# A change to a kernel

A Trainium2 kernel in raw Bass for eight cores. Each change is traced through the code before it is run; then its result is given, and at the end why.

## The inputs

From the reference program:

~~~python
kernel_name = 'mk_xattn_seq_d4_seqx_r8_eb9bf3'
~~~

The reference program's inputs, by name, type and shape, before any split over the cores:

~~~text
x: float32 [8, 100, 256]
ctx_1024: float32 [8, 1444, 128]
pos_1xS: int32 [1, 100]
mask_BxS2_bk0: bool [8, 1444]
mask_BxS_ik0: int32 [8, 100]
L0_xattn_ln_q_g: float32 [256]
L0_xattn_ln_q_b: float32 [256]
L0_xattn_Wq: float32 [256, 1024]
L0_xattn_Wkv: float32 [128, 2048]
L0_xattn_Wo: float32 [1024, 256]
L0_xattn_attn_gate: float32 [1]
L0_xattn_ln_ff_g: float32 [256]
L0_xattn_ln_ff_b: float32 [256]
L0_xattn_W1: float32 [256, 1024]
L0_xattn_W2: float32 [1024, 256]
L0_xattn_ff_gate: float32 [1]
L1_xattn_ln_in_w: float32 [256]
L1_xattn_ln_post_attn_w: float32 [256]
L1_xattn_ln_post_cross_w: float32 [256]
L1_xattn_v_qkv: float32 [256, 768]
L1_xattn_l_qkv: float32 [256, 768]
L1_xattn_v_dense: float32 [256, 256]
L1_xattn_l_dense: float32 [256, 256]
L1_xattn_cq_w: float32 [256, 128]
L1_xattn_ckv_w: float32 [128, 256]
L1_xattn_cdense_w: float32 [128, 256]
L1_xattn_v_gate: float32 [256, 688]
L1_xattn_v_up: float32 [256, 688]
L1_xattn_v_down: float32 [688, 256]
L1_xattn_l_gate: float32 [256, 688]
L1_xattn_l_up: float32 [256, 688]
L1_xattn_l_down: float32 [688, 256]
L2_xattn_W_mem: float32 [256, 128]
L2_xattn_W_gate: float32 [256, 512]
L2_xattn_b_gate: float32 [256]
L2_xattn_norm_w: float32 [256]
L3_xattn_W_mem: float32 [256, 128]
L3_xattn_W_gate: float32 [256, 512]
L3_xattn_b_gate: float32 [256]
L3_xattn_norm_w: float32 [256]
~~~

## The kernel

This version passes the check below. Parts that the changes do not touch are left out, as marked.

~~~python
import numpy as np
import concourse.bass as bass
from concourse import mybir
from contextlib import ExitStack
FP32 = mybir.dt.float32
FP32R = mybir.dt.float32r
U8 = mybir.dt.uint8
I32 = mybir.dt.int32
ALU = mybir.AluOpType
ACT = mybir.ActivationFunctionType
AX = mybir.AxisListType
CORES = 8
P = 128
S, D = 100, 256
C = D // P
SK, DM = 1444, 128
HEADS = 16
DH0 = 64
F0 = HEADS * DH0
M0 = F0 // P
HD1, CHD1 = 16, 8
FF1 = 688
FC1 = -(-FF1 // P)
BIG = 3.0e38
CAUSAL = 1.0e30
FMAX = 3.4e38
CHUNKS, FULL = 12, 10
TAIL = (SK - FULL * P) // 2
assert FULL * P + 2 * TAIL == SK
PIECES = [(0, 512), (512, 1024), (1024, SK)]
NP = len(PIECES)
def chunk_rows(c):
    return P if c < FULL else TAIL
def chunk_start(c):
    return c * P if c < FULL else FULL * P + (c - FULL) * TAIL
UNITS0 = [[P] * 4, [P] * 3, [P] * 3, [P, P, HEADS * S - 12 * P]]
QUADS = 4
ROUNDS = HEADS // QUADS
HQ = P // QUADS
EARLY = (3, 2, 6)
RING = 3
TILES1 = ROUNDS * CHUNKS
CVW = 2 * HQ - 2 * CHD1
AHEAD1 = CHUNKS + 3
RING1 = 4
MAX_ROW = 3 * CHD1
QP = 4
def head_at(n):
    return 2 * n if n < HEADS // 2 else 2 * n - HEADS + 1
GU = [[0, 1, 2], [3, 4], [5]]
VEC = {n: k for k, n in enumerate(
    ["ln_q_g", "ln_q_b", "ln_ff_g", "ln_ff_b", "ln_in", "ln_cross", "ln_post", "n2", "n3", "b2", "b3"])}
SIGNS = 2 * len(VEC)
NVEC = SIGNS + 3 + ROUNDS
VAR_BANK = [1, 1, 1, 1, 7, 4, 4]
TOKEN_COL = {2: 0, 5: 1}
def build_layers(nc, ins, out, kparts):
    ctx = ExitStack()
    with ctx:
        def sb(name, shape, dt=FP32):
            return ctx.enter_context(nc.sbuf_tensor(name, shape, dt))
        def sem(name):
            return ctx.enter_context(nc.semaphore(name))
        x = sb("x", [P, C, S])
        xc = sb("xc", [P, C, S])
        xn = sb("xn", [P, C, S])
# ... lines 67 to 100 left out
        early = sb("early", [P, 10240])
        wqkv = sb("wqkv", [P, 2, C, 3 * D])
        wdn1 = sb("wdn1", [P, 2, C, D])
        wcqs = sb("wcqs", [P, C, ROUNDS, P])
        wck = sb("wck", [P, DM])
        wcv = sb("wcv", [P, DM])
        wcd = sb("wcd", [P, D])
        wmem = sb("wmem", [P, 2, C, DM])
        wmemT = sb("wmemT", [P, 2, D])
        wgate = sb("wgate", [P, 2, 4, D])
        ps = ctx.enter_context(nc.psum_tensor("ps", [P, 8, 512], FP32))
        thi, tlo = split[:, 0:SK], split[:, SK:2 * SK]
        nhi, nlo = (split[:, 2 * SK + n * CHUNKS * DM:2 * SK + (n + 1) * CHUNKS * DM]
                    .rearrange("p (c d) -> p c d", c=CHUNKS) for n in range(2))
        kraw = early[:, 0:ROUNDS * SK].rearrange("p (r k) -> p r k", r=ROUNDS)
        kst = split[:, 0:ROUNDS * SK].rearrange("p (r k) -> p r k", r=ROUNDS)
        khi, klo = bias[:, :].bitcast(FP32R), outT[:, 0:SK].bitcast(FP32R)
        qhi, qlo = qr[:, 0, :], qr[:, 1, :]
        qz = qr[:, 0, :].rearrange("p (r g q) -> p r g q", r=ROUNDS, g=QUADS)
        pthi, ptlo = pt[:, :, 0, :], pt[:, :, 1, :]
        mask_u8 = wide[:, 6, 0:SK // 4].bitcast(U8)
        wq = early[:, 0:2048].rearrange("p (c n) -> p c n", c=C)
        wk0 = early[:, 2048:3072].rearrange("p (c n) -> p c n", c=M0)
        wv0 = early[:, 3072:4096]
        wo = early[:, 4096:6144].rearrange("p (c n) -> p c n", c=M0)
# ... lines 126 to 148 left out
        rot = flat[:, 6300:6300 + P]
# ... lines 150 to 165 left out
        fused = flat[:, 600:800].rearrange("p (c t) -> p c t", c=C)
        diag1 = diag[0:S, 0, 0:S]
        def vcol(name, c):
            return vec[:, 2 * VEC[name] + c:2 * VEC[name] + c + 1]
        token_of = vec[0:S, SIGNS:SIGNS + 1]
        q_lo_rows, q_sign = (vec[:, SIGNS + n:SIGNS + n + 1] for n in range(1, 3))
        def round_rows(r):
            return vec[:, SIGNS + 3 + r:SIGNS + 4 + r]
        load = {n: sem(f"load_{n}") for n in [
            "x", "consts", "pos", "ctxT", "wq", "wk0", "mask", "ctx", "wv0", "wo", "w12", "qkv", "rot", "d1", "l1att", "kparts", "kst",
            "mem", "gate", "gu", "down"]}
        consts = sem("consts")
        mean_mm, centred, squared, var_mm = sem("mean_mm"), sem("centred"), sem("squared"), sem("var_mm")
        std_ok, norm_step, norm_ok = sem("std_ok"), sem("norm_step"), sem("norm_ok")
        tok_std, tok_ok, gfold = sem("tok_std"), sem("tok_ok"), sem("gfold")
        gates_ok, pos_ok, cossin_mm, cossin_ok, vm_ok = (
            sem(n) for n in ("gates_ok", "pos_ok", "cossin_mm", "cossin_ok", "vm_ok"))
        DENSE = ["q0", "o0", "f1", "f2", "qk", "rt", "vt", "d1", "cq", "cd", "gu", "dn",
                 "qm2", "qm3", "mc2", "mc3", "g2", "g3"]
        mm = {n: sem(f"{n}_mm") for n in DENSE}
        ev = {n: sem(f"{n}_ev") for n in DENSE if n not in ("rt", "cq", "gu", "mc2", "mc3")}
        xe_l = sem("xe_l")
        ATT = ["q_mm", "q_hi", "q_lo", "t_hi", "t_lo", "n_hi", "n_lo", "bias", "s_mm", "s_neg", "nmax", "p_exp", "rden",
               "diag", "t_mm", "pt_hi", "pt_lo", "pv_mm", "rb_mm", "rb_sb", "o_ev", "c_mm", "c_ev"]
        A0 = {n: sem(f"a0_{n}") for n in ATT}
        A1 = {n: sem(f"a1_{n}") for n in ["q_z", "q_p", "s_mm", "smax", "nmax", "neg_t", "st_mm", "p_exp", "pv_mm",
                                          "pv_cp", "u_ok", "den_mm", "o_ev", "made"]}
        k_mm, k_hi, k_fin, k_st, cv_mm, cv_ok = (sem(n) for n in ("k_mm", "k_hi", "k_fin", "k_st", "cv_mm", "cv_ok"))
        rope, kbd_ok, kbd_p, sa_s, sa_x, sa_den, sa_e, sa_t, sa_pt, sa_pv, sa_rec, sa_rb = (
            sem(n) for n in ("rope", "kbd_ok", "kbd_p", "sa_s", "sa_x", "sa_den", "sa_e", "sa_t", "sa_pt", "sa_pv",
                             "sa_rec", "sa_rb"))
        sa_made, fold_mm, fold_ok = sem("sa_made"), sem("fold_mm"), sem("fold_ok")
        gu_silu, gu_h, gu_v = sem("gu_silu"), sem("gu_h"), sem("gu_v")
        AM = {l: {n: sem(f"a{l}_{n}") for n in ["s_mm", "nmax", "p_exp", "diag", "t_mm", "pt_a", "pt_v",
                                                "pv_mm", "rb_mm", "rb_sb", "o_ev"]} for l in (2, 3)}
        fuse = sem("fuse")
        stored = sem("stored")
        def wait(eng, s, n):
            if n > 0:
                eng.wait_ge(s, n)
        def unit_index(g, u):
            return sum(len(x_) for x_ in UNITS0[:g]) + u
        def unit_col(g, u):
            return P * unit_index(g, u)
        def slot0(g, u):
            return 4 * (g % 2) + u
        def plan0(k):
            if k == len(UNITS0) - 1:
                return []
            pieces = [(k + 1, u, j) for u in range(len(UNITS0[k + 1])) for j in range(NP)]
            n = len(pieces)
            first = 4 if k == 0 else 0
            return [(m * 8 // n if m >= first else -1, it) for m, it in enumerate(pieces)]
        EXPS = [4, 8, 9, 10]
        EXP_LAG = 1
        RDEN0, RB0 = 1, 8
        def piece1(n):
            return n // (QUADS * NP), n // NP % QUADS, n % NP
        STEPS1 = TILES1 // 2
        def pieces_by(t):
            return min(ROUNDS * QUADS * NP, AHEAD1 + t + 1 + min(3, max(t, 0) // 4))
        def pieces1(t):
            return range(pieces_by(t - 1), pieces_by(t))
        NEG_STEP = {}
# ... lines 230 to 234 left out
        def _(sp):
            def ld(dst, src, s):
                sp.dma_start(dst, src).then_inc(load[s], 16)
            ld(x[:, :, :], ins["xT"], "x")
            ld(vec[:, :], ins["vec"], "consts")
# ... lines 240 to 263 left out
            ld(wcd[:, :], ins["wcd"], "l1att")
            for l in range(2):
                ld(wmem[:, l, :, :], ins["wmem"][l], "mem")
                ld(wmemT[:, l, :], ins["wmemT"][l], "mem")
                ld(wgate[:, l, :, :], ins["wgate"][l], "gate")
            sp.wait_ge(A0["t_mm"], len(UNITS0) * CHUNKS)
            ld(rot, ins["rot"], "rot")
            ld(causal, ins["causal"], "rot")
            ld(densel, ins["densel"], "rot")
            sp.wait_ge(mm["o0"], 1)
            for g in range(QUADS):
                ld(kraw[HQ * g + 3 * CHD1:HQ * (g + 1), :, :],
                   ins["kpad"].rearrange("d (r k) -> d r k", r=ROUNDS), "kst")
            sp.wait_ge(k_hi, NP)
            sp.dma_start(kparts[0], khi.bitcast(FP32)).then_inc(load["kparts"], 16)
            sp.wait_ge(k_fin, NP)
            sp.dma_start(kparts[1], klo.bitcast(FP32)).then_inc(load["kparts"], 16)
            sp.wait_ge(load["kparts"], 32)
            for g in range(QUADS):
                for n, part in enumerate((0, 1, 0)):
                    row = HQ * g + n * CHD1
                    ld(kraw[row:row + CHD1, :, :],
                       kparts[part].rearrange("(g r d) k -> g d r k", g=QUADS, r=ROUNDS)[g], "kst")
            sp.wait_ge(mm["f2"], 1)
            sp.wait_ge(k_st, ROUNDS)
            for g in range(2):
                for e in range(2):
                    ld(wgu[:, g, e, :, :], ins["gu"][g, e], "gu")
            for e in range(2):
                ld(wdown[:, e, 0:FC1 - 1, :],
                   ins["down"][e, 0:(FC1 - 1) * P, :].rearrange("(c p) n -> p c n", p=P), "down")
                ld(wdown[0:FF1 % P, e, FC1 - 1, :], ins["down"][e, (FC1 - 1) * P:FF1, :], "down")
            sp.wait_ge(norm_ok, 2 * 4)
            sp.dma_start(out, x[:, :, :]).then_inc(stored, 16)
            sp.wait_ge(stored, 16)
        @block.tensor
        def _(pe):
            def mean(n):
                if n == 0:
                    pe.wait_ge(load["x"], 16)
                    pe.wait_ge(consts, 1)
                else:
                    pe.wait_ge(ev["o0"], 1)
                for c in range(C):
                    last = pe.matmul(ps[:, 0, 0:S], avg[:, :], x[:, c, :], start=c == 0, stop=c == C - 1)
                last.then_inc(mean_mm, 1)
            def var(n):
                pe.wait_ge(squared, n + 1)
                for c in range(C):
                    last = pe.matmul(ps[:, VAR_BANK[n], 0:S], avg[:, :], xn[:, c, :], start=c == 0, stop=c == C - 1)
                if n in TOKEN_COL:
                    for c in range(C):
                        last = pe.matmul(ps[0:S, VAR_BANK[n], P:P + 1], xn[:, c, :], avg[:, 0:1],
                                         start=c == 0, stop=c == C - 1)
                last.then_inc(var_mm, 1)
            def dense(dst, ops):
                for n, (w, v) in enumerate(ops):
                    last = pe.matmul(dst, w, v, start=n == 0, stop=n == len(ops) - 1)
                return last
            def k_piece(j):
                k0, k1 = PIECES[j]
                if j == 0:
                    pe.wait_ge(load["l1att"], 64)
                wait(pe, k_fin, j - 1)
                pe.matmul(ps[:, 6 + j % 2, 0:k1 - k0], wck[:, :], rawT[:, k0:k1], start=True, stop=True).then_inc(k_mm, 1)
            def cv_tile(t):
                if t < 2:
                    pe.wait_ge(k_fin, NP - t)
                else:
                    pe.wait_ge(cv_ok, t - 1)
                for c in range(4 * t, 4 * t + 4):
                    last = pe.matmul(ps[0:chunk_rows(c), 6 + t % 2, (c % 4) * DM:(c % 4 + 1) * DM],
                                     rawT[:, chunk_start(c):chunk_start(c) + chunk_rows(c)], wcv[:, :],
                                     start=True, stop=True)
                last.then_inc(cv_mm, 1)
            def keep_warm(n, bank):
                for _ in range(n):
                    pe.matmul(ps[:, bank, :], qlo[:, 0:P], qlo[:, 0:512], start=True, stop=True)
            def start_clock(n):
                for _ in range(n):
                    pe.matmul(ps[:, 7, 0:P], avg[:, :], ones[:, :], start=True, stop=True)
            pe.wait_ge(consts, 2)
            start_clock(EARLY[0])
            mean(0)
# ... lines 348 to 381 left out
            def t0_tile(k, c):
                tt = k * CHUNKS + c
                if c == 0:
                    pe.wait_ge(a["p_exp"], unit_index(k, len(UNITS0[k]) - 1) + 1)
                wait(pe, a["pt_lo"], tt - RING + 1)
                for u, rows in enumerate(UNITS0[k]):
                    last = pe.transpose(ps[0:chunk_rows(c), 3 + tt % RING, u * P:u * P + rows],
                                        wide[0:rows, slot0(k, u), chunk_start(c):chunk_start(c) + chunk_rows(c)],
                                        ident[0:rows, 0:rows])
                last.then_inc(a["t_mm"], 1)
            def pv0_tile(k, c):
                tt, kr, w = k * CHUNKS + c, chunk_rows(c), sum(UNITS0[k])
                if c == 0:
                    pe.wait_ge(a["n_lo"], 1)
                    wait(pe, a["o_ev"], k)
                pe.wait_ge(a["pt_lo"], tt + 1)
                for i, (lh, rh) in enumerate([(nhi, pthi), (nhi, ptlo), (nlo, pthi)]):
                    last = pe.matmul(ps[:, 6, 0:w], lh[0:kr, c, :], rh[0:kr, tt % RING, 0:w],
                                     start=c == 0 and i == 0, stop=c == CHUNKS - 1 and i == 2)
                last.then_inc(a["pv_mm"], 1)
            def rb0(k):
                pe.wait_ge(a["diag"], k + 1)
                wait(pe, a["rb_sb"], k)
                if k == 0:
                    pe.wait_ge(cossin_ok, 1)
                for u, rows in enumerate(UNITS0[k]):
                    last = pe.matmul(ps[:, 7, u * P:u * P + rows], ones[0:rows, :], diag[0:rows, u, 0:rows],
                                     start=True, stop=True)
                last.then_inc(a["rb_mm"], 1)
            def c0_heads(ns):
                for n in ns:
                    h = head_at(n)
                    r, p_ = DH0 * (h % 2), h // 2
                    last = pe.matmul(ps[r:r + DH0, p_ // 4, (p_ % 4) * S:(p_ % 4 + 1) * S],
                                     wv0[:, h * DH0:(h + 1) * DH0], outT[:, n * S:(n + 1) * S], start=True, stop=True)
                return last
# ... lines 418 to 473 left out
            def experts(w, c0, c1):
                return [(w[:, e, c, c0:c1], xe[:, e, c, :]) for e in range(2) for c in range(C)]
# ... lines 476 to 490 left out
            for m in range(4):
                last = pe.matmul(ps[:, 4, m * S:(m + 1) * S], rot, qk[:, m, :], start=True, stop=True)
            last.then_inc(mm["rt"], 1)
            cv_tile(1)
            cv_tile(2)
            pe.wait_ge(rope, 3)
            for n in range(4):
                pe.wait_ge(kbd_ok if n < 2 else kbd_p, n % 2 + 1)
                pe.matmul(ps[0:S, n, 0:4 * S], qk[:, n // 2, :], kbd[:, 4 * n:4 * n + 4, :], start=False, stop=True)\
                  .then_inc(sa_s, 1)
            pe.wait_ge(load["mem"], 64)
            pe.wait_ge(load["gate"], 32)
            pe.wait_ge(cv_ok, 4)
            for l in range(2):
                for c in range(C):
# ... lines 506 to 530 left out
            pe.wait_ge(xe_l, 2)
            pe.wait_ge(load["d1"], 32)
            for m in range(C):
                last = dense(ps[:, 2 + m, 0:S], experts(wdn1, m * P, (m + 1) * P))
            last.then_inc(mm["d1"], 1)
            keep_warm(2, 4)
            pe.wait_ge(gfold, C)
            pe.wait_ge(ev["d1"], 1)
            for r in range(ROUNDS):
                last = dense(ps[:, 0, r * S:(r + 1) * S], [(wcqs[:, c, r, :], x[:, c, :]) for c in range(C)])
                if r == 1:
                    var(3)
            last.then_inc(mm["cq"], 1)
            b = A1
            def s1_piece(n):
                r, g, j = piece1(n)
                k0, k1 = PIECES[j]
                if n == 0:
                    pe.wait_ge(b["q_z"], 1)
                elif j == 0 and g == 0:
                    pe.wait_ge(b["q_p"], 3 + r)
                if j == 0 and g == 0:
                    pe.wait_ge(k_st, r + 1)
                wait(pe, b["smax"], n - NP + 1)
                pe.matmul(ps[0:S, j, 0:k1 - k0], qz[:, r, g, :], kst[:, r, k0:k1], start=True, stop=True)\
                  .then_inc(b["s_mm"], 1)
            def neg1(r):
                pe.wait_ge(b["nmax"], r + 1)
                if r == 0:
                    pe.wait_ge(fold_ok, 2)
                pe.transpose(ps[:, 7, P:P + S], negs[:, r, :], ident[0:S, 0:S]).then_inc(b["neg_t"], 1)
            def st1_tile(t):
                r, c = divmod(t, CHUNKS)
                kr, ks = chunk_rows(c), chunk_start(c)
                if c == 0:
                    pe.wait_ge(b["q_z"], r + 2)
                wait(pe, b["p_exp"], t - RING + 1)
                pe.matmul(ps[0:kr, 3 + t % RING, 0:QUADS * S], kst[:, r, ks:ks + kr],
                          qz[:, r, :, :].rearrange("p g q -> p (g q)"), start=True, stop=True).then_inc(b["st_mm"], 1)
            def pv1_tile(t):
                r, c = divmod(t, CHUNKS)
                kr, w = chunk_rows(c), HQ // 2 * (r // 2)
                if t == 0:
                    pe.wait_ge(cv_ok, 4)
                    pe.wait_ge(b["made"], 1)
                if c == 0:
# ... lines 577 to 582 left out
            def den1(r):
                pe.wait_ge(b["pv_cp"], r + 1)
                pe.matmul(ps[:, 7, 0:S], densel[:, r, :], csum[:, r, :], start=r == 0, stop=r == ROUNDS - 1)\
                  .then_inc(b["den_mm"], 1)
# ... lines 587 to 620 left out
            def gu_batch(i):
                for g in range(2):
                    for m in GU[i]:
                        rows = min(P, FF1 - m * P)
                        k = (m - GU[i][0]) * S
                        last = dense(ps[0:rows, 2 * i + g, k:k + S],
                                     [(wgu[:, g, e, c, m * P:m * P + rows], xe[:, e, c, :])
                                      for e in range(2) for c in range(C)])
                    last.then_inc(mm["gu"], 1)
            def down_batch(i):
                pe.wait_ge(gu_v, i + 1)
                for c in GU[i]:
                    rows = min(P, FF1 - c * P)
                    for m in range(C):
                        for e in range(2):
                            last = pe.matmul(ps[:, 6 + m, 0:S], wdown[0:rows, e, c, m * P:(m + 1) * P],
                                             hexp[0:rows, e, c, :], start=c == 0 and e == 0,
                                             stop=c == FC1 - 1 and e == 1)
                return last
# ... lines 640 to 645 left out
            for l in (2, 3):
# ... lines 647 to 656 left out
                def gate_x(m):
                    for n in range(C):
                        pe.matmul(ps[:, 5 + 2 * m, 0:S], wgate[:, l - 2, n, m * P:(m + 1) * P], x[:, n, :],
                                  start=n == 0, stop=False)
# ... lines 661 to 671 left out
                def transposes(j):
                    pe.wait_ge(a_["p_exp"], j + 1)
                    for c in range(4 * j, 4 * j + 4):
                        kr, ks = chunk_rows(c), chunk_start(c)
                        bank = 3 + j if j < 2 else 2 if c < FULL else 1
                        last = pe.transpose(ps[0:kr, bank, (c % 4) * S:(c % 4 + 1) * S], probs[:, ks:ks + kr],
                                            ident[0:S, 0:S])
                    last.then_inc(a_["t_mm"], 1)
                def pv(c0, c1):
                    for c in range(c0, c1):
                        kr = chunk_rows(c)
                        last = pe.matmul(ps[:, 6, 0:S], rawn[0:kr, c, :], ptm[0:kr, c * S:(c + 1) * S],
                                         start=c == 0, stop=c == CHUNKS - 1)
                    return last
# ... lines 686 to 701 left out
                for m in range(C):
                    pe.matmul(ps[:, 5 + 2 * m, 0:S], wgate[:, l - 2, 2, m * P:(m + 1) * P], oT, start=False, stop=True)\
                      .then_inc(mm[f"g{l}"], 1)
                for c in range(C):
                    last = pe.matmul(ps[:, 1, c * S:(c + 1) * S], wmemT[:, l - 2, c * P:(c + 1) * P], oT,
                                     start=True, stop=True)
                last.then_inc(mm[f"mc{l}"], 1)
            var(6)
        @block.scalar
        def _(act):
            tables = [0]
            def table(func):
                act.activation(warm[:, tables[0]:tables[0] + 1], eps5[:, 0:1], func)
                tables[0] += 1
            def norm(n, then, centre=False, piece=None, token=None):
                if centre:
                    act.wait_ge(centred, n + 1)
                    src = xc
                else:
                    if n == 2:
                        act.wait_ge(ev["f2"], 1)
                    elif n == 3:
                        act.wait_ge(ev["d1"], 1)
                    elif n == 4:
                        act.wait_ge(ev["cd"], 1)
                    src = x
                if n < 5:
                    act.activation(xn[:, :, :], src[:, :, :], ACT.Square).then_inc(squared, 1)
                if piece is not None:
                    k_hi_piece(piece)
                act.wait_ge(var_mm, n + 1)
                act.activation(rstd[:, :], ps[:, VAR_BANK[n], 0:S], ACT.Sqrt, bias=(eps5 if centre else eps6)[:, 0:1])\
                   .then_inc(std_ok, 1)
                if token is not None:
                    act.activation(rtok[0:S, token:token + 1], ps[0:S, VAR_BANK[n], P:P + 1], ACT.Sqrt,
                                   bias=eps6[0:S, 0:1]).then_inc(tok_std, 1)
                if then is not None:
                    table(then)
            def k_hi_piece(j):
                k0, k1 = PIECES[j]
                act.wait_ge(k_mm, j + 1)
                act.activation(khi[:, k0:k1], ps[:, 6 + j % 2, 0:k1 - k0], ACT.Copy).then_inc(k_hi, 1)
            def k_stack(r):
                if r == 0:
                    act.wait_ge(load["kst"], 16 * 4 * QUADS)
                act.activation(kst[:, r, :], kraw[:, r, :], ACT.Copy).then_inc(k_st, 1)
            def cv_out(t):
                act.wait_ge(cv_mm, t + 1)
                if t == 0:
                    act.wait_ge(A1["made"], 1)
                n = HQ // 2
                for k, (rows, c0, c1) in enumerate([(P, 0, 4)] if t < 2 else [(P, 0, 2), (TAIL, 2, 4)]):
                    bank = ps[0:rows, 6 + t % 2, :].rearrange("p (c g s d) -> p c g s d", c=4, g=QUADS, s=2)
                    for side in range(2):
                        last = act.activation(cvx[0:rows, 4 * t + c0:4 * t + c1, :, side * HQ:side * HQ + n],
                                              bank[:, c0:c1, :, side, :], ACT.Copy)
                    last.then_inc(cv_ok, 1)
            act.wait_ge(consts, 1)
            table(ACT.Sqrt)
            norm(0, ACT.Exp, centre=True)
            act.wait_ge(load["consts"], 32)
            act.activation(tgate[:, :], tgate[:, :], ACT.Tanh).then_inc(gates_ok, 1)
            for half in range(2):
                act.wait_ge(mm["q0"], half + 1)
                act.activation(big8[:, 4 * half:4 * half + 4, :],
                               ps[:, 2 + half, 0:4 * S].rearrange("p (m t) -> p m t", m=4), ACT.Copy, scale=DH0 ** -0.5)\
                   .then_inc(ev["q0"], 1)
            a = A0
            for xq in range(QP):
                act.wait_ge(a["q_mm"], xq + 1)
                act.activation(qhi[:, 4 * S * xq:4 * S * (xq + 1)], ps[:, 4 + xq, 0:4 * S], ACT.Copy).then_inc(a["q_hi"], 1)
            def p0_exp(g, u):
                s, m = slot0(g, u), UNITS0[g][u]
                act.wait_ge(a["nmax"], unit_index(g, u) + 1)
                act.activation(wide[0:m, s, :], wide[0:m, s, :], ACT.Exp, bias=negmax[0:m, s:s + 1], scale=-1.0,
                               accum_out=den[0:m, s:s + 1]).then_inc(a["p_exp"], 1)
            def pt0_hi(k, c):
                tt, kr, w = k * CHUNKS + c, chunk_rows(c), sum(UNITS0[k])
                wait(act, a["pv_mm"], tt - RING + 1)
                act.wait_ge(a["t_mm"], tt + 1)
                act.activation(pthi[0:kr, tt % RING, 0:w], ps[0:kr, 3 + tt % RING, 0:w], ACT.Copy).then_inc(a["pt_hi"], 1)
            def rb0_out(k):
                w = sum(UNITS0[k])
                wait(act, a["o_ev"], k)
                act.wait_ge(a["rb_mm"], k + 1)
                act.activation(rbc[:, 0:w], ps[:, 7, 0:w], ACT.Copy).then_inc(a["rb_sb"], 1)
            def c0_out(half):
                act.wait_ge(a["c_mm"], half + 1)
                act.activation(big8[:, 4 * half:4 * half + 4, :], ps[:, half, 0:4 * S]
                               .rearrange("p (m t) -> p m t", m=4), ACT.Copy).then_inc(a["c_ev"], 1)
            for u in range(len(UNITS0[0])):
                p0_exp(0, u)
# ... lines 794 to 813 left out
            for half in range(2):
                act.wait_ge(mm["f1"], half + 1)
                act.activation(big8[:, 4 * half:4 * half + 4, :],
                               ps[:, 2 + half, 0:4 * S].rearrange("p (m t) -> p m t", m=4), ACT.Gelu)\
# ... lines 818 to 820 left out
            cv_out(0)
            act.wait_ge(mm["qk"], 1)
            for half in range(2):
                act.activation(qk[:, 2 * half:2 * half + 2, :],
                               ps[:, 4, 2 * S * half:2 * S * (half + 1)].rearrange("p (m t) -> p m t", m=2), ACT.Copy,
                               scale=HD1 ** -0.5 if half == 0 else 1.0).then_inc(ev["qk"], 1)
            act.wait_ge(mm["vt"], 1)
            act.wait_ge(sa_made, 2)
            act.wait_ge(tok_ok, 1)
            for i in range(2):
                heads = ps[0:S, 5, 0:D].rearrange("p (h i d) -> p h i d", i=2, d=HD1)
                act.activation(vtok.rearrange("p (h i) d -> p h i d", i=2)[:, :, i, i * HD1:(i + 1) * HD1],
                               heads[:, :, i, :], ACT.Copy, scale=rtok[0:S, 0:1]).then_inc(ev["vt"], 1)
            cv_out(1)
            cv_out(2)
# ... lines 836 to 841 left out
                    act.activation(sself[:, n, h * S:(h + 1) * S], ps[0:S, n, h * S:(h + 1) * S], ACT.Exp,
                                   bias=rec16[0:S, 0, 4 * n + h:4 * n + h + 1]).then_inc(sa_e, 1)
            for n in range(4):
                act.wait_ge(sa_t, n + 1)
                act.activation(ptself[:, n, :], ps[0:S, n, 0:4 * S], ACT.Copy).then_inc(sa_pt, 1)
            for l in range(2):
                act.wait_ge(fold_mm, l + 1)
                act.activation(wgate[:, l, 2, :], ps[:, 6 + l, 0:D], ACT.Copy).then_inc(fold_ok, 1)
            table(ACT.Sqrt)
            k_stack(0)
            norm(3, ACT.Exp)
            for r in range(1, ROUNDS):
                k_stack(r)
            b = A1
            def p1_exp(t):
                kr = chunk_rows(t % CHUNKS)
                wait(act, b["pv_mm"], t - RING1 + 1)
                act.wait_ge(b["st_mm"], t + 1)
                act.activation(pt32[0:kr, t % RING1, 0:QUADS * S], ps[0:kr, 3 + t % RING, 0:QUADS * S], ACT.Exp)\
                   .then_inc(b["p_exp"], 1)
            def pv1_out(r):
                act.wait_ge(b["pv_mm"], CHUNKS * (r + 1))
                act.activation(csum[:, r, :], ps[:, 6, 0:S], ACT.Copy).then_inc(b["pv_cp"], 1)
            for p_ in range(STEPS1 + 1):
                if p_ < STEPS1:
                    p1_exp(2 * p_)
                    p1_exp(2 * p_ + 1)
                if p_ > 0 and 2 * p_ % CHUNKS == 0:
                    pv1_out(2 * p_ // CHUNKS - 1)
            table(ACT.Sqrt)
            norm(4, ACT.Silu)
            for i, ms in enumerate(GU):
# ... lines 874 to 878 left out
            for l in (2, 3):
                a_ = AM[l]
                if l == 3:
                    table(ACT.Sqrt)
                act.wait_ge(mm[f"qm{l}"], 1)
                act.activation(qm, ps[:, 3, 0:S], ACT.Copy, scale=D ** -0.5).then_inc(ev[f"qm{l}"], 1)
                if l == 3:
                    norm(5, ACT.Exp, token=1)
# ... lines 887 to 891 left out
                act.wait_ge(a_["t_mm"], 3)
                act.activation(ptm[:, 8 * S:10 * S], ps[:, 2, 0:2 * S], ACT.Copy).then_inc(a_["pt_a"], 1)
                act.wait_ge(a_["rb_mm"], 1)
                act.activation(rbc[:, 0:S], ps[:, 0, 0:S], ACT.Copy).then_inc(a_["rb_sb"], 1)
                table(ACT.Sigmoid)
                for m in range(C):
                    act.wait_ge(mm[f"g{l}"], m + 1)
                    act.activation(gate[:, m, :], ps[:, 5 + 2 * m, 0:S], ACT.Sigmoid, bias=vcol(f"b{l}", m))\
                       .then_inc(ev[f"g{l}"], 1)
# ... lines 901 to 903 left out
        def _(dve):
            steps = [0]
            def chain(ins_):
                steps[0] += 1
                ins_.then_inc(norm_step, 1)
                dve.wait_ge(norm_step, steps[0])
            def both(ap):
                return ap.unsqueeze(1).to_broadcast([P, C, S])
            def centre(n):
                dve.wait_ge(mean_mm, n + 1)
                dve.tensor_tensor(xc[:, :, :], x[:, :, :], both(ps[:, 0, 0:S]), ALU.subtract).then_inc(centred, 1)
            def norm(n, g, bvec=None, src=x, dst=xn, piece=None):
                if piece is not None:
                    k_lo_piece(piece)
                dve.wait_ge(std_ok, n + 1)
                chain(dve.reciprocal(rstd[:, :], rstd[:, :]))
                if bvec is not None:
                    for c in range(C):
                        last = dve.scalar_tensor_tensor(xn[:, c, :], src[:, c, :], vcol(g, c), rstd[:, :],
                                                        ALU.mult, ALU.mult)
                    chain(last)
                    for c in range(C):
                        dve.tensor_scalar(xn[:, c, :], xn[:, c, :], vcol(bvec, c), None, ALU.add).then_inc(norm_ok, 1)
                    return
                for c in range(C):
                    dve.scalar_tensor_tensor(dst[:, c, :], src[:, c, :], vcol(g, c), rstd[:, :], ALU.mult, ALU.mult)\
                       .then_inc(norm_ok, 1)
            def operands(name, g):
                dve.wait_ge(ev[name], 1)
                dve.wait_ge(vm_ok, 3)
                for e, m in enumerate((vm, lm)):
                    for c in range(C):
                        last = dve.scalar_tensor_tensor(xe[:, e, c, :], x[:, c, :], vcol(g, c), m[:, :], ALU.mult, ALU.mult)
                last.then_inc(xe_l, 1)
            def deviations(n):
                dve.wait_ge(std_ok, n + 1)
                chain(dve.reciprocal(rstd[:, :], rstd[:, :]))
            def token_deviations(k):
                dve.wait_ge(tok_std, k + 1)
                dve.reciprocal(rtok[0:S, k:k + 1], rtok[0:S, k:k + 1]).then_inc(tok_ok, 1)
            def residual(name, bank, gcol=None):
                dve.wait_ge(mm[name], 1)
                if gcol is None:
                    dve.tensor_tensor(x[:, :, :], ps[:, bank:bank + 2, 0:S], x[:, :, :], ALU.add).then_inc(ev[name], 1)
                else:
                    dve.scalar_tensor_tensor(x[:, :, :], ps[:, bank:bank + 2, 0:S], tgate[:, gcol:gcol + 1], x[:, :, :],
                                             ALU.mult, ALU.add).then_inc(ev[name], 1)
            def k_lo_piece(j):
                k0, k1 = PIECES[j]
                dve.wait_ge(k_hi, j + 1)
                dve.tensor_tensor(klo[:, k0:k1], ps[:, 6 + j % 2, 0:k1 - k0], khi[:, k0:k1].bitcast(FP32), ALU.subtract)\
                   .then_inc(k_fin, 1)
# ... lines 956 to 985 left out
            def r0den(g):
                s, e = slot0(g, 0), slot0(g, 0) + len(UNITS0[g])
                dve.wait_ge(a["p_exp"], unit_index(g, len(UNITS0[g]) - 1) + 1)
                wait(dve, a["diag"], g)
                last_rows = UNITS0[g][-1]
                if last_rows < P:
                    dve.reciprocal(rdn[:, s:e - 1], den[:, s:e - 1])
                    dve.reciprocal(rdn[0:last_rows, e - 1:e], den[0:last_rows, e - 1:e]).then_inc(a["rden"], 1)
                else:
                    dve.reciprocal(rdn[:, s:e], den[:, s:e]).then_inc(a["rden"], 1)
            def pt0_lo(k, c):
                tt, kr, w = k * CHUNKS + c, chunk_rows(c), sum(UNITS0[k])
                dve.wait_ge(a["pt_hi"], tt + 1)
                dve.tensor_tensor(ptlo[0:kr, tt % RING, 0:w], ps[0:kr, 3 + tt % RING, 0:w],
                                  pthi[0:kr, tt % RING, 0:w].bitcast(FP32), ALU.subtract).then_inc(a["pt_lo"], 1)
            def o0_ev(k):
                w, c0 = sum(UNITS0[k]), unit_col(k, 0)
                dve.wait_ge(a["pv_mm"], (k + 1) * CHUNKS)
                dve.wait_ge(a["rb_sb"], k + 1)
                dve.tensor_tensor(outT[:, c0:c0 + w], ps[:, 6, 0:w], rbc[:, 0:w], ALU.mult).then_inc(a["o_ev"], 1)
# ... lines 1006 to 1086 left out
            def s1_max(n):
                r, g, j = piece1(n)
                k0, k1 = PIECES[j]
                scores, best = ps[0:S, j, 0:k1 - k0], negmin3[0:S, QUADS * (r % 2) + g, j:j + 1]
                dve.wait_ge(b["s_mm"], n + 1)
                dve.tensor_reduce(best, scores, AX.X, ALU.max).then_inc(b["smax"], 1)
                if (n + 1) % (QUADS * NP) == 0:
                    if r == 0:
                        dve.wait_ge(b["made"], 2)
                    dve.wait_ge(b["smax"], n + 1)
                    dve.tensor_reduce(negs[:, r, MAX_ROW:P:HQ], negmin3[0:S, QUADS * (r % 2):QUADS * (r % 2 + 1), :], AX.X, ALU.max, negate=True)\
                       .then_inc(b["nmax"], 1)
            def neg1_out(r):
                dve.wait_ge(b["neg_t"], r + 1)
                for g in range(QUADS):
                    q = slice(HQ * g, HQ * (g + 1))
                    last = dve.tensor_tensor(qz[q, r, g, :], ps[q, 7, P:P + S], qfin[q, r, :], ALU.add)
                last.then_inc(b["q_z"], 1)
            def u1(r):
                dve.wait_ge(b["pv_cp"], r + 1)
                if r == 0:
                    dve.tensor_scalar(cT, csum[:, r, :], round_rows(r), None, ALU.mult).then_inc(b["u_ok"], 1)
                else:
                    dve.wait_ge(b["u_ok"], r)
                    dve.scalar_tensor_tensor(cT, csum[:, r, :], round_rows(r), cT, ALU.mult, ALU.add).then_inc(b["u_ok"], 1)
# ... lines 1112 to 1138 left out
                def tokens(ap):
                    return ap[0:rows].unsqueeze(1).to_broadcast([rows, len(ms), S])
                def bank(g):
                    return ps[0:rows, 2 * i + g, 0:len(ms) * S].rearrange("p (m t) -> p m t", t=S)
# ... lines 1143 to 1154 left out
            for l in (2, 3):
# ... lines 1156 to 1178 left out
                dve.wait_ge(ev[f"g{l}"], 2)
                dve.wait_ge(mm[f"mc{l}"], 1)
                mc = ps[:, 1, 0:2 * S].rearrange("p (c t) -> p c t", c=C)
                dve.tensor_tensor(gate[:, :, :], mc, gate[:, :, :], ALU.mult).then_inc(fuse, 1)
# ... lines 1183 to 1190 left out
        def _(pool):
            pool.memset(avg[:, :], 1.0 / D)
            pool.memset(eps5[:, :], 1e-5)
            pool.memset(eps6[:, :], 1e-6).then_inc(consts, 1)
            pool.memset(ones[:, :], 1.0)
            pool.memset(vm[:, :], 0.0).then_inc(consts, 1)
            pool.wait_ge(consts, 2)
            pool.wait_ge(load["pos"], 16 * 6)
            pool.tensor_copy(pos_f, pos_i).then_inc(pos_ok, 1)
            pool.wait_ge(pos_ok, 1)
# ... lines 1201 to 1205 left out
            pool.wait_ge(pos_ok, 4)
            pool.wait_ge(load["consts"], 32)
            pool.tensor_scalar(onehot, pos_f[0:S, :], token_of, None, ALU.is_equal).then_inc(pos_ok, 1)
            pool.tensor_scalar(tt_one, tt_i, 1.0, None, ALU.is_equal).then_inc(vm_ok, 1)
            pool.wait_ge(vm_ok, 1)
            pool.tensor_tensor(vm[:, 0:S - 1], tt_one[:, 0:S - 1], tt_one[:, 1:S], ALU.mult).then_inc(vm_ok, 1)
            pool.wait_ge(vm_ok, 2)
            pool.tensor_scalar(lm[:, :], vm[:, :], -1.0, 1.0, ALU.mult, ALU.add).then_inc(vm_ok, 1)
            a = A0
            pool.wait_ge(load["ctx"], 32)
            pool.tensor_copy(nhi[:, 0:FULL, :], rawn[:, 0:FULL, :]).then_inc(a["n_hi"], 1)
            pool.tensor_copy(nhi[0:TAIL, FULL:CHUNKS, :], rawn[0:TAIL, FULL:CHUNKS, :]).then_inc(a["n_hi"], 1)
# ... lines 1218 to 1221 left out
            for g in range(len(UNITS0)):
# ... lines 1223 to 1225 left out
                for u, m in enumerate(UNITS0[g]):
                    last = pool.tensor_scalar(diag[0:m, u, 0:m], ident[0:m, 0:m], rdn[0:m, s + u:s + u + 1], None, ALU.mult)
                last.then_inc(a["diag"], 1)
            pool.wait_ge(load["l1att"], 64)
            for c in range(C):
                pool.tensor_scalar(wcqs[:, c, :, :], wcqs[:, c, :, :], vcol("ln_cross", c), float(np.float32(CHD1 ** -0.5)),
                                   ALU.mult, ALU.mult).then_inc(gfold, 1)
            pool.wait_ge(A0["t_mm"], len(UNITS0) * CHUNKS)
            pool.wait_ge(A0["pv_mm"], len(UNITS0) * CHUNKS)
            pool.wait_ge(load["rot"], 48)
            pool.tensor_copy(ident_r, ident[0:S, 0:S])
            pool.tensor_copy(causal_r, causal).then_inc(sa_made, 1)
            pool.memset(vtok[:, :, :], 0.0).then_inc(sa_made, 1)
            pool.memset(cvx[:, :, :, HQ // 2:HQ], 1.0).then_inc(A1["made"], 1)
            pool.wait_ge(a["rb_mm"], len(UNITS0))
            pool.memset(negs, 0.0).then_inc(A1["made"], 1)
            pool.wait_ge(rope, 3)
            for n in range(2, 4):
                pool.tensor_tensor(kbd[:, 4 * n:4 * n + 4, :], qk[:, 2 + n // 2, :].unsqueeze(1).to_broadcast([P, 4, S]),
# ... lines 1245 to 1248 left out
            rest = slice(S, ROUNDS * S)
            pool.tensor_scalar(qsgn[:, rest].bitcast(FP32R), cqs[:, rest], q_sign, None, ALU.mult).then_inc(b["q_p"], 1)
            pool.wait_ge(b["q_p"], 1)
            pool.tensor_scalar(cqs[:, rest], cqs[:, rest], q_lo_rows, None, ALU.mult).then_inc(b["q_p"], 1)
            pool.wait_ge(b["q_p"], 2)
            pool.tensor_tensor(qfin[:, 1:ROUNDS, :].rearrange("p r q -> p (r q)"), cqs[:, rest], qsgn[:, rest], ALU.add)\
# ... lines 1255 to 1260 left out
            for c in range(C):
                pool.tensor_scalar(wmem[:, 1, c, :], wmem[:, 1, c, :], vcol("n2", c), None, ALU.mult).then_inc(gfold, 1)
    return nc
def _columns(v):
    return v.reshape(C, P).T
def _chunks(w):
    return w.reshape(-1, P, w.shape[1]).transpose(1, 0, 2)
def _stacked(w):
    s = np.zeros((w.shape[0], ROUNDS, QUADS, HQ), w.dtype)
    heads = w.reshape(w.shape[0], QUADS, ROUNDS, CHD1).transpose(0, 2, 1, 3)
    for n in range(3):
        s[:, :, :, n * CHD1:(n + 1) * CHD1] = heads
    return s.reshape(w.shape[0], ROUNDS, P)
# ... lines 1274 to 1276 left out
    rot = np.zeros((P, P), f)
# ... lines 1278 to 1281 left out
    row, col = np.arange(P)[:, None, None], np.arange(P)[None, None, :]
# ... lines 1283 to 1290 left out
def kernel(**inputs):
# ... lines 1292 to 1296 left out
    g1 = lambda k: g["L1_xattn_" + k]
    wkv, ckv = g0("Wkv"), g1("ckv_w")
# ... lines 1299 to 1302 left out
    marks = ([np.arange(P, dtype=f), q_lo, np.where(block_of == 2, f(-1), f(1))]
             + [(block_of == r).astype(f) for r in range(ROUNDS)])
    shared = dict(
        pos=g["pos_1xS"].reshape(S), gates=np.concatenate([g0("attn_gate"), g0("ff_gate")]),
        vec=np.concatenate([_columns(v) for v in vec] + [m[:, None] for m in marks], 1),
        wq=_chunks(g0("Wq")), wk0=_chunks(wkv[:, :F0].T), wv0=wkv[:, F0:], wo=_chunks(g0("Wo")),
        w1=_chunks(g0("W1")), w2=_chunks(g0("W2")),
        qkv=np.stack([_chunks(g1("v_qkv")), _chunks(g1("l_qkv"))]),
        dense1=np.stack([_chunks(g1("v_dense")), _chunks(g1("l_dense"))]),
        wcqs=_stacked(g1("cq_w")).reshape(C, P, ROUNDS, P).transpose(1, 0, 2, 3), wck=ckv[:, :DM], kpad=np.repeat((np.arange(HQ - 3 * CHD1) == 0).astype(f)[:, None], ROUNDS * SK, 1),
        wcv=ckv[:, DM:], wcd=g1("cdense_w"),
        gu=np.stack([np.stack([_chunks(g1(e + k)) for e in ("v_", "l_")]) for k in ("gate", "up")]),
        down=np.stack([g1("v_down"), g1("l_down")]),
        wmem=np.stack([_chunks(g[f"L{n}_xattn_W_mem"]) for n in (2, 3)]),
        wmemT=np.stack([g[f"L{n}_xattn_W_mem"].T for n in (2, 3)]),
        wgate=np.stack([_chunks(g[f"L{n}_xattn_W_gate"].T) for n in (2, 3)]),
        **_constants())
    shared = {n: np.ascontiguousarray(v) for n, v in shared.items()}
    maps = []
    for core in range(CORES):
        own = dict(xT=g["x"][core].T.reshape(C, P, S).transpose(1, 0, 2), ctx=g["ctx_1024"][core],
                   ctxT=g["ctx_1024"][core].T, mask=g["mask_BxS2_bk0"][core], tt=g["mask_BxS_ik0"][core])
        maps.append({"in_" + n: np.ascontiguousarray(v) for n, v in own.items()} | {"in_" + n: v for n, v in shared.items()})
    nc = bacc.Bacc("TRN2", target_bir_lowering=False, num_devices=1)
    aps = {n[3:]: nc.dram_tensor(n, v.shape, mybir.dt.from_np(v.dtype), kind="ExternalInput").ap()
           for n, v in maps[0].items()}
    out = nc.dram_tensor("out_xT", (P, C, S), FP32, kind="ExternalOutput").ap()
    kparts = nc.dram_tensor("kparts", (2, P, SK), FP32, kind="Internal").ap()
    build_layers(nc, aps, out, kparts)
    r = run_bass_kernel_spmd(nc, maps, core_ids=list(range(CORES)))
    return np.stack([r.results[core]["out_xT"].transpose(2, 1, 0).reshape(S, D) for core in range(CORES)])
~~~

## The check

Each version is built for the chip and then run in the instruction-level simulator with its race detector on. The run must end, and the outputs must be finite and agree with the reference within bounds. A version can fail by a data race, a semaphore race, a deadlock, NaN or inf, wrong values, a read of memory that it has not written, or a refusal by the build. The simulator fills memory that was never written with NaN and refuses most reads of bytes that still belong to an earlier tile.

## Change 1, to the kernel above

~~~diff
--- before.py
+++ after.py
@@ -54,7 +54,7 @@
 NVEC = SIGNS + 3 + ROUNDS
 VAR_BANK = [1, 1, 1, 1, 7, 4, 4]
 TOKEN_COL = {2: 0, 5: 1}
-def build_layers(nc, ins, out, kparts):
+def build_layers(nc, ins, out):
     ctx = ExitStack()
     with ctx:
         def sb(name, shape, dt=FP32):
@@ -112,7 +112,6 @@
         thi, tlo = split[:, 0:SK], split[:, SK:2 * SK]
         nhi, nlo = (split[:, 2 * SK + n * CHUNKS * DM:2 * SK + (n + 1) * CHUNKS * DM]
                     .rearrange("p (c d) -> p c d", c=CHUNKS) for n in range(2))
-        kraw = early[:, 0:ROUNDS * SK].rearrange("p (r k) -> p r k", r=ROUNDS)
         kst = split[:, 0:ROUNDS * SK].rearrange("p (r k) -> p r k", r=ROUNDS)
         khi, klo = bias[:, :].bitcast(FP32R), outT[:, 0:SK].bitcast(FP32R)
         qhi, qlo = qr[:, 0, :], qr[:, 1, :]
@@ -172,7 +171,7 @@
         def round_rows(r):
             return vec[:, SIGNS + 3 + r:SIGNS + 4 + r]
         load = {n: sem(f"load_{n}") for n in [
-            "x", "consts", "pos", "ctxT", "wq", "wk0", "mask", "ctx", "wv0", "wo", "w12", "qkv", "rot", "d1", "l1att", "kparts", "kst",
+            "x", "consts", "pos", "ctxT", "wq", "wk0", "mask", "ctx", "wv0", "wo", "w12", "qkv", "rot", "d1", "l1att", "kst",
             "mem", "gate", "gu", "down"]}
         consts = sem("consts")
         mean_mm, centred, squared, var_mm = sem("mean_mm"), sem("centred"), sem("squared"), sem("var_mm")
@@ -190,7 +189,7 @@
         A0 = {n: sem(f"a0_{n}") for n in ATT}
         A1 = {n: sem(f"a1_{n}") for n in ["q_z", "q_p", "s_mm", "smax", "nmax", "neg_t", "st_mm", "p_exp", "pv_mm",
                                           "pv_cp", "u_ok", "den_mm", "o_ev", "made"]}
-        k_mm, k_hi, k_fin, k_st, cv_mm, cv_ok = (sem(n) for n in ("k_mm", "k_hi", "k_fin", "k_st", "cv_mm", "cv_ok"))
+        k_mm, k_hi, k_fin, k_one, cv_mm, cv_ok = (sem(n) for n in ("k_mm", "k_hi", "k_fin", "k_one", "cv_mm", "cv_ok"))
         rope, kbd_ok, kbd_p, sa_s, sa_x, sa_den, sa_e, sa_t, sa_pt, sa_pv, sa_rec, sa_rb = (
             sem(n) for n in ("rope", "kbd_ok", "kbd_p", "sa_s", "sa_x", "sa_den", "sa_e", "sa_t", "sa_pt", "sa_pv",
                              "sa_rec", "sa_rb"))
@@ -270,22 +269,20 @@
             ld(rot, ins["rot"], "rot")
             ld(causal, ins["causal"], "rot")
             ld(densel, ins["densel"], "rot")
-            sp.wait_ge(mm["o0"], 1)
-            for g in range(QUADS):
-                ld(kraw[HQ * g + 3 * CHD1:HQ * (g + 1), :, :],
-                   ins["kpad"].rearrange("d (r k) -> d r k", r=ROUNDS), "kst")
+            def stack(r, n, part):
+                for g in range(QUADS):
+                    row, of = HQ * g + n * CHD1, HQ * g + r * CHD1
+                    ld(kst[row:row + CHD1, r, :].bitcast(FP32), part[of:of + CHD1, :].bitcast(FP32), "kst")
+            sp.wait_ge(k_one, 1)
             sp.wait_ge(k_hi, NP)
-            sp.dma_start(kparts[0], khi.bitcast(FP32)).then_inc(load["kparts"], 16)
+            stack(0, 0, khi)
+            stack(0, 2, khi)
             sp.wait_ge(k_fin, NP)
-            sp.dma_start(kparts[1], klo.bitcast(FP32)).then_inc(load["kparts"], 16)
-            sp.wait_ge(load["kparts"], 32)
-            for g in range(QUADS):
-                for n, part in enumerate((0, 1, 0)):
-                    row = HQ * g + n * CHD1
-                    ld(kraw[row:row + CHD1, :, :],
-                       kparts[part].rearrange("(g r d) k -> g d r k", g=QUADS, r=ROUNDS)[g], "kst")
+            stack(0, 1, klo)
+            for r in range(1, ROUNDS):
+                for n, part in enumerate((khi, klo, khi)):
+                    stack(r, n, part)
             sp.wait_ge(mm["f2"], 1)
-            sp.wait_ge(k_st, ROUNDS)
             for g in range(2):
                 for e in range(2):
                     ld(wgu[:, g, e, :, :], ins["gu"][g, e], "gu")
@@ -550,7 +547,7 @@
                 elif j == 0 and g == 0:
                     pe.wait_ge(b["q_p"], 3 + r)
                 if j == 0 and g == 0:
-                    pe.wait_ge(k_st, r + 1)
+                    pe.wait_ge(load["kst"], 16 * 3 * QUADS * (r + 1))
                 wait(pe, b["smax"], n - NP + 1)
                 pe.matmul(ps[0:S, j, 0:k1 - k0], qz[:, r, g, :], kst[:, r, k0:k1], start=True, stop=True)\
                   .then_inc(b["s_mm"], 1)
@@ -741,10 +738,6 @@
                 k0, k1 = PIECES[j]
                 act.wait_ge(k_mm, j + 1)
                 act.activation(khi[:, k0:k1], ps[:, 6 + j % 2, 0:k1 - k0], ACT.Copy).then_inc(k_hi, 1)
-            def k_stack(r):
-                if r == 0:
-                    act.wait_ge(load["kst"], 16 * 4 * QUADS)
-                act.activation(kst[:, r, :], kraw[:, r, :], ACT.Copy).then_inc(k_st, 1)
             def cv_out(t):
                 act.wait_ge(cv_mm, t + 1)
                 if t == 0:
@@ -848,10 +841,7 @@
                 act.wait_ge(fold_mm, l + 1)
                 act.activation(wgate[:, l, 2, :], ps[:, 6 + l, 0:D], ACT.Copy).then_inc(fold_ok, 1)
             table(ACT.Sqrt)
-            k_stack(0)
             norm(3, ACT.Exp)
-            for r in range(1, ROUNDS):
-                k_stack(r)
             b = A1
             def p1_exp(t):
                 kr = chunk_rows(t % CHUNKS)
@@ -1232,6 +1222,7 @@
                                    ALU.mult, ALU.mult).then_inc(gfold, 1)
             pool.wait_ge(A0["t_mm"], len(UNITS0) * CHUNKS)
             pool.wait_ge(A0["pv_mm"], len(UNITS0) * CHUNKS)
+            pool.memset(kst.bitcast(FP32), 1.0).then_inc(k_one, 1)
             pool.wait_ge(load["rot"], 48)
             pool.tensor_copy(ident_r, ident[0:S, 0:S])
             pool.tensor_copy(causal_r, causal).then_inc(sa_made, 1)
@@ -1309,7 +1300,7 @@
         w1=_chunks(g0("W1")), w2=_chunks(g0("W2")),
         qkv=np.stack([_chunks(g1("v_qkv")), _chunks(g1("l_qkv"))]),
         dense1=np.stack([_chunks(g1("v_dense")), _chunks(g1("l_dense"))]),
-        wcqs=_stacked(g1("cq_w")).reshape(C, P, ROUNDS, P).transpose(1, 0, 2, 3), wck=ckv[:, :DM], kpad=np.repeat((np.arange(HQ - 3 * CHD1) == 0).astype(f)[:, None], ROUNDS * SK, 1),
+        wcqs=_stacked(g1("cq_w")).reshape(C, P, ROUNDS, P).transpose(1, 0, 2, 3), wck=ckv[:, :DM],
         wcv=ckv[:, DM:], wcd=g1("cdense_w"),
         gu=np.stack([np.stack([_chunks(g1(e + k)) for e in ("v_", "l_")]) for k in ("gate", "up")]),
         down=np.stack([g1("v_down"), g1("l_down")]),
@@ -1327,7 +1318,6 @@
     aps = {n[3:]: nc.dram_tensor(n, v.shape, mybir.dt.from_np(v.dtype), kind="ExternalInput").ap()
            for n, v in maps[0].items()}
     out = nc.dram_tensor("out_xT", (P, C, S), FP32, kind="ExternalOutput").ap()
-    kparts = nc.dram_tensor("kparts", (2, P, SK), FP32, kind="Internal").ap()
-    build_layers(nc, aps, out, kparts)
+    build_layers(nc, aps, out)
     r = run_bass_kernel_spmd(nc, maps, core_ids=list(range(CORES)))
     return np.stack([r.results[core]["out_xT"].transpose(2, 1, 0).reshape(S, D) for core in range(CORES)])
~~~

### Trace

1. Hunks in order.
- `build_layers` loses the argument `kparts`.
- View `kraw` (over `early`) goes.
- The semaphore `load["kparts"]` goes.
- `k_st` is replaced by `k_one`.
- SP: the `kpad` loads, two DRAM stores and twelve DRAM loads are replaced by `stack(r, n, part)`, SBUF to SBUF into `kst`. `wait_ge(k_st, ROUNDS)` goes.
- PE `s1_piece`: the wait becomes `load["kst"] >= 192 * (r + 1)`.
- ACT: `k_stack` and its four calls go, and with them the wait for `load["kst"]` at 256.
- Pool: `memset(kst.bitcast(FP32), 1.0)` increments `k_one`.
- Host: `kpad` and the DRAM tensor `kparts` go.

2. Names. No printed line still uses `kraw`, `k_st`, `kparts` or `kpad`. The call `build_layers(nc, aps, out)` matches the new signature. Closed for the printed lines.

3. Contents of `kst`. Old rows of quadrant g: 32g..32g+7 hi, +8..+15 lo, +16..+23 hi. From 32g+24 came `kpad`, `(np.arange(8) == 0)`: a single row of ones and seven of zeros. New: the memset puts 1.0 in every row, and stack overwrites rows n*8..n*8+7 for n = 0, 1, 2. Rows 25 to 31 of a quadrant are now 1 instead of 0. Does that change scores? The multiplier is `qz = ps + qfin`. The ps part is the transpose of `negs`, memset to 0.0 and written only at `MAX_ROW:P:HQ`, that is 24, 56, 88, 120. `qfin` comes from `wcqs`, and `_stacked` starts from zeros and fills only n = 0..2, so its rows 24 to 31 are 0. Products are 1 * 0 = 0. Closed by `s = np.zeros(...)` and `pool.memset(negs, 0.0)`.

4. Row source. The old store put `khi` in DRAM and read it as `(g r d)`: row g*32 + r*8 + d. The new `of = HQ * g + r * CHD1` gives the same row. For r = 3, g = 3: 96 + 24 = 120..127, in bounds. Destination for n = 2, g = 3: 112..119, in bounds. Partitions come from dim 0 of each pattern, one row per step. Both sides are bitcast to FP32, so the DMA does not cast, and SP may issue it. `khi` was written through an FP32R view, so the bits copied are already rounded, and 1.0 needs no rounding. Whether the builder demands an FP32R producer for `kst` is not shown by a printed line; the Trainium skill does not say.

5. The memset over `split[:, 0:5776]`. The bytes hold thi/tlo at 0..2887, nhi at 2888..4423 and part of nlo from 4424. Who still reads them? nhi and nlo are read by `pv0_tile`, and Pool has waited `A0["pv_mm"]` at 48 = 4 * 12. The last wave's scores precede its exponentials and its transposes, and `t_mm` at 48 is waited too. nhi and nlo were written before those reads. Memset before the DMAs: `sp.wait_ge(k_one, 1)`. Closed for the printed users; other views of `split` would stand in left-out lines 126 to 165.

6. Can SP and Pool wait on each other? Pool waits `load["rot"]` at 48 after the memset; SP issues those three loads before `k_one`. SP's `k_hi` and `k_fin` waits depend on ACT, DVE and PE pieces gated by `load["l1att"]`, loaded earlier. No cycle appears in the printed lines.

7. DMAs against the k pieces. `stack(0, 0, khi)` follows `k_hi >= 3`, and `stack(0, 1, klo)` follows `k_fin >= 3`. All source bytes exist before the reads. Good.

8. The removed `k_st` wait guarded wgu and wdown landing on bytes that `kraw` used. `kraw` is gone, so no read of it remains to guard. The removed ACT wait also ordered later ACT work after the copies. Any later writer of `bias` or `outT` that relied on it may write through a view defined in left-out lines; not followed.

9. The semaphore count. `stack` issues 4 DMAs, each adding 16 to `load["kst"]`. Round 0: three stacks, 12 DMAs, 192. Rounds 1, 2 and 3: 192 each, ending at 384, 576 and 768. The thresholds in `s1_piece` are 192, 384, 576 and 768. As totals they agree. Is 192 proof that round 0 has landed?

10. After `stack(0, 1, klo)` the loop `for r in range(1, ROUNDS)` issues 36 more DMAs on the same semaphore with no wait between. All 48 may be in flight while PE waits for 192. The Trainium skill's page on DMA states that when two DMAs in flight share one semaphore, a lower threshold can be met by the later one's early engine completions, and that completion is not FIFO per issuing engine. It adds that an HWDGE DMA on k engines has 16 - k written at once without waiting for data. Here the outer dim is 8 partitions, so k is 8 and each DMA gives 8 immediately.

11. By hand: 48 DMAs at 8 each give 384 from the sequencer alone. So `load["kst"] >= 192` can be passed, for r = 0, with no round-0 bytes landed, and `>= 384` for r = 1 likewise. In whole-16 terms too, 11 DMAs of round 0 plus one of round 1 make 192. For r = 3, 768 needs every increment and is sound; r = 0, 1 and 2 are not.

12. Does another wait hide this? PE's first piece also waits `b["q_z"]` or `b["q_p"]`, chains from queries, not from these DMAs. SP waits `mm["f2"]` next, never `load["kst"]`. No printed engine other than PE waits on it. The old code had one wait at 256 = 16 * (4 + 12), the total of all its DMAs, so no later increment could stand in; likewise `load["mem"]` at 64 and `load["rot"]` at 48 are totals. The new partial thresholds are a different kind of wait.

13. Consequence: the matmul `kst[:, r, k0:k1]` at r = 0 could read bytes not yet landed, which is also an unordered access. The root is a wait that different increments can meet, independent of timing in a given run, so a detector that tracks increments should name the semaphore.

14. Weighing. Layout, rows, the ones and the memset hold. The intermediate waits on `load["kst"]` are faulty whatever the schedule. The leftovers are a builder rule on FP32R producers and unseen reuse of `split`, `bias` or `outT`. The expected first failure is a semaphore race at the round-0 wait for 192.

Verdict before the run: it fails with a semaphore race (chance of passing: 12 in 100).

### Result

The version failed with a semaphore race.

~~~text
SemaphoreRace: PE (I-1043) waits for semaphore $115 load_kst >= 192, which can be met by SP (I-91) (incremented it to 16), SP (I-92) (incremented it to 32), SP (I-93) (incremented it to 48), SP (I-94) (incremented it to 64), SP (I-95) (incremented it to 80), SP (I-96) (incremented it to 96), SP (I-97) (incremented it to 112), SP (I-98) (incremented it to 128), SP (I-100) (incremented it to 144), SP (I-101) (incremented it to 160), SP (I-102) (incremented it to 176), SP (I-103) (incremented it to 192) and also by SP (I-128) (incremented it to 592), SP (I-129) (incremented it to 608), SP (I-130) (incremented it to 624), SP (I-131) (incremented it to 640), SP (I-132) (incremented it to 656), SP (I-133) (incremented it to 672), SP (I-134) (incremented it to 688), SP (I-135) (incremented it to 704), SP (I-136) (incremented it to 720), SP (I-137) (incremented it to 736), SP (I-138) (incremente
~~~

## Trying a fix

Steps 9 to 12 found it. The message sets the twelve round-0 DMAs (16 to 192) against SP's I-128 onward (592 and up, round 3; the text is cut). A wait on SP before each later round orders its increments after the counted ones, with no extra semaphores.

~~~diff
--- before.py
+++ after.py
@@ -281,4 +281,5 @@
             stack(0, 1, klo)
             for r in range(1, ROUNDS):
+                sp.wait_ge(load["kst"], 16 * 3 * QUADS * r)
                 for n, part in enumerate((khi, klo, khi)):
                     stack(r, n, part)
~~~

SP now waits for 192, 384 and 576, each the full total issued so far, so no later increment can meet those waits or the equal ones in s1_piece. The final 768 is a full total too. SP waits only on its own DMAs, so no cycle arises. What remains is likely reuse of bias, outT or split in left-out lines, once ordered by the removed ACT and k_st waits; that keeps the chance well below certain. Chance of passing: 70 in 100.

The patched version failed with a data race.

~~~text
RaceCondition: Single-core race (core 0)
WRITE(outT) without proper synchronization with prior op READ(outT) that updates load_kst to 656, but this WRITE only waited on load_kst >= 576. The prior op is SDMA packets on HWDGE queue of SP (qSPDynamicHW) engines 0,1,2,3,4,5,6,7 (#76 on engine 0).
Prior Instruction I-135 :  SP DMACopy out=[dt.float32@split_set+52012:[[5960, 8], [1, 1444]]] in=[dt.float32@outT_set+38400:[[1600, 8], [1, 1444]]] queue=qSPDynamicHW mode=Copy oob_is_err=True cce_op=AluOpType.bypass single_packet=False ant_dge_precooked=False  update:S[load_kst]+=16
Current Instruction I-2062 : ACT Activation wait:S[a1_pv_mm]>=12 out=[dt.float32@outT_set:[[1600, 128], [1, 100]]] in=[dt.float32@ps_set+3072:[[4096, 128], [1, 100]], 0, 1, 0] func=ActivationFunctionType.Copy  update:S[a1_pv_cp]++1
~~~

### A second try, on top of the first

The semaphore race is gone and a second fault that it hid now shows. SP's I-135 is the 41st load, so it brings load_kst to 656: round 3, n = 1, g = 0, klo rows 24 to 31 of outT. ACT's I-2062 waits a1_pv_mm >= 12 and writes 100 columns from bank 6: pv1_out(0), whose csum likely views outT. The strongest count behind it is 576, from PE's r = 2 wait in s1_piece; 656 exceeds it. The change turned SP's stack loads into late readers of klo and removed the ACT wait for all of load_kst that k_stack(0) held. ACT must have the total, 16 * 3 * QUADS * ROUNDS = 768, before the first csum write. Placing it there leaves the per-round starts of s1_piece as the change made them.

~~~diff
--- before.py
+++ after.py
@@ -852,4 +852,6 @@
                    .then_inc(b["p_exp"], 1)
             def pv1_out(r):
+                if r == 0:
+                    act.wait_ge(load["kst"], 16 * 3 * QUADS * ROUNDS)
                 act.wait_ge(b["pv_mm"], CHUNKS * (r + 1))
                 act.activation(csum[:, r, :], ps[:, 6, 0:S], ACT.Copy).then_inc(b["pv_cp"], 1)
~~~

The total 768 needs every stack load, so all reads of khi and klo end before csum is written, and DVE's later work behind pv_cp inherits that order. No increment follows 768, so the new wait cannot be met early. SP's loads need nothing from this point of ACT, so no deadlock follows. The remaining risk is another writer over bias or outT in left-out lines that follows neither this wait nor PE's wait for 768. Chance of passing: 80 in 100.

The patched version passed the check.

The run confirms that both faults are gone under the check; it was not run on a chip. The patch cures them, with more order than needed: SP holds each later round's loads, and the gate and down loads behind them, until the earlier rounds have landed, which gives up overlap between rounds. The view of `csum` over `outT` was a guess, since its line is left out; the race message bears it out. The first hunk alone was run and left the data race; the second was not run alone.

## Why change 1 failed

The Trainium skill's DMA page gives the first rule: DMAs in flight that share a semaphore need not complete in issue order, so an intermediate count does not tell which bytes have landed. A partial wait is sound if the later increments are ordered after it, or after the increments that it counts. Before the change, the one wait at `16 * 4 * QUADS` = 256 was the total of all `kst` loads.

The second rule: a DMA that SP issues out of SBUF reads its source until it completes, so a new write there by a compute engine must be ordered behind a wait that covers that DMA. Before the change, SP waited for `load["kparts"]` at 32, the end of its reads of `khi` and `klo`. It issued the stack loads only then, and ACT's wait for 256 passed that order on.

A chip is exposed to the first fault too. By the page's rule for k, 8 partitions give k = 8, so SP adds 8 per DMA at once, without waiting for any data, and PE could read unlanded `kst` bytes. Not run.

The trace in hindsight. Steps 10 and 11 decided it, and both hold: 36 later DMAs run on one semaphore, and 48 * 8 = 384 can come from the sequencer alone. The first message confirms the r = 0 wait; r = 1 and r = 2 follow by the same argument.

Steps 4, 5 and 8 left doubts. The patched version keeps the memset and the bitcasts and passes, so the build accepts them and the simulator finds no fault in them. Step 8's doubt, a later writer of `bias` or `outT`, was a real second fault: the removed ACT wait had ordered such a writer, and the run after the first patch found it in `outT`. No run named one in `bias`.

To carry over. When one wait for a total is split into rising partial waits on a DMA semaphore, check whether later DMAs on that semaphore can be in flight together with the ones that an earlier wait counts. If so, give each group its own semaphore and a wait for its full count, or issue each group only after a wait for the earlier ones. When a wait is removed, check also which later writes to the DMAs' source buffers it ordered.
